# A change to a kernel

A Trainium2 kernel in raw Bass. Each change is traced through the code before it is run; then its result is given, and at the end why.

## The inputs

The reference program's inputs, by name, type and shape:

~~~text
x: float32 [2, 512, 512]
ctx_512: float32 [2, 1024, 128]
g_xattn: float32 [1]
g_ffn: float32 [1]
L0_xattn_Wq: float32 [2048, 512]
L0_xattn_w_kc_q: float32 [16, 128, 384]
L0_xattn_w_kc_kv: float32 [16, 128, 128]
L0_xattn_W_qr: float32 [16, 384, 64]
L0_xattn_W_kr: float32 [16, 128, 64]
L0_xattn_Wo: float32 [512, 2048]
L0_ffn_w1: float32 [2048, 512]
L0_ffn_g1: float32 [512]
L0_ffn_w2: float32 [2048, 512]
L0_ffn_g2: float32 [512]
L0_ffn_w3: float32 [512, 2048]
L0_ffn_g3: float32 [2048]
~~~

## The kernel

This version passes the check below. Parts that the changes do not touch are left out, as marked.

~~~python
from contextlib import ExitStack
import numpy as np
import concourse.bass as bass
from concourse import mybir
ALU = mybir.AluOpType
ACT = mybir.ActivationFunctionType
F32 = mybir.dt.float32
F32R = mybir.dt.float32r
BF16 = mybir.dt.bfloat16
FP8 = mybir.dt.float8e4
I32 = mybir.dt.int32
AX_X = mybir.AxisListType.X
P = 128
BATCH, SEQ, DIM = 2, 512, 512
LCTX, DC = 1024, 128
HEADS, HK, DCQ, R = 16, 128, 384, 64
FF = 2048
TOK = BATCH * SEQ
TT = TOK // P
ST = SEQ // P
LT = LCTX // P
DT = DIM // P
QT = DCQ // P
PAIRS = HEADS // 2
UNITS = 2 * HEADS
NF = 512
WPARTS = 4
WHALF = FF // 2
LN_EPS = 1e-05
RMS_EPS = 1e-08
QMAX = 127.0
MAGIC = 1.5 * 2.0 ** 23
ATANH_HALF = 0.5493061443340549
SCORE_STEP = {0: 0, 1: 1, 3: 2, 4: 3}
EXP_STEP = {s + 1: t for s, t in SCORE_STEP.items()}
INV_STEP = {s + 2: t for s, t in SCORE_STEP.items()}
PV_STEP = [[(1, 6)], [(1, 7)], [], [(0, 0), (0, 1)], [(0, 2)], [(0, 3)], [(0, 4)], [(0, 5)]]
ET_RING = 4
CTX_STEP = 2
WEIGHT_STEPS = {0: (3,), 1: (4,), 3: (0, 3, 6, 7)}
SIDE_STEPS = [(0, 1, 2, 4, 5, 6, 7), (1, 2, 3, 5, 6, 7), (0, 1, 2, 4, 5, 6, 7), (2, 5)]
# ... lines 42 to 53 left out
PROLOGUE_TASKS = [("m",), ("a",), ("k", 0, 0), ("k", 0, 1), ("q", 0), ("k", 1, 0), ("k", 1, 1)]
def orders(first, last):
    seq = [t for w in range(4) for _, t in sorted(side_tasks(w, first, last).items())]
    skip = ST if first else 0
    return {t: i + skip for i, t in enumerate(seq)}
ORDER = {"first": orders(True, False), "mid": orders(False, False), "last": orders(False, True)}
SIDE_PER_PAIR = len(ORDER["mid"])
SIDE_BASE = len(PROLOGUE_TASKS) - ST
HI_KINDS = ("q", "k", "b")
HI_ORDER = {v: {t: i for i, t in enumerate([t for t in o if t[0] in HI_KINDS])} for v, o in ORDER.items()}
HI_PER_PAIR = len(HI_ORDER["mid"])
HI_BASE = sum(t[0] in HI_KINDS for t in PROLOGUE_TASKS)
def side_index(p, variant, task):
    return SIDE_PER_PAIR * p + (SIDE_BASE + ORDER[variant][task])
def hi_index(p, variant, task):
    return HI_PER_PAIR * p + (HI_BASE + HI_ORDER[variant][task])
LN_VAR_DONE = 3
ROPE_DONE = 5
def build(nc, A):
    with ExitStack() as ctx:
        def sb(name, shape, dt=F32):
            return ctx.enter_context(nc.sbuf_tensor(name, shape, dt))
        def pst(name, shape, dt=F32):
            return ctx.enter_context(nc.psum_tensor(name, shape, dt))
        def sem(name):
            return ctx.enter_context(nc.semaphore(name))
# ... lines 80 to 82 left out
        wq8 = sb("wq8", [P, 3 * WPARTS, FF], FP8)
        E = sb("E", [P, 2, ST, LCTX])
# ... lines 85 to 90 left out
        g_tanh = small[:, 59:61]
# ... lines 92 to 100 left out
        def sa(name, shape, dt=F32):
            return att.enter_context(nc.sbuf_tensor(name, shape, dt))
# ... lines 103 to 130 left out
        qn12 = sb("qn12", [P, 2, 2, DIM], BF16)
        q12T = sb("q12T", [P, 2, 2, DT, P], BF16)
        y_f = sb("y_f", [P, 2, DIM])
        yg = sb("yg", [P, 2, 2, DIM])
        junk = sb("junk", [P, FF + DIM])
        sil = sb("sil", [P, 2, NF])
        h_f = sb("h_f", [P, 2, FF])
        hg = sb("hg", [P, 2, FF])
        qn3 = sb("qn3", [P, 2, FF], BF16)
        q3T = sb("q3T", [P, 2, FF // P, P], BF16)
        identb = sb("identb", [P, P], BF16)
        fs = sb("fs", [P, 128])
        f_atanh = fs[:, 0:3]
        f_scr = fs[:, 3:21]
        f_w127 = fs[:, 21:24]
        y_ms = fs[:, 24:26]
        y_rms = fs[:, 26:28]
        y_am = fs[:, 28:32]
        y_fac = fs[:, 32:36]
        y_deq = fs[:, 36:40]
        h_ms = fs[:, 40:42]
        h_rms = fs[:, 42:44]
        h_am4 = fs[:, 44:52]
        h_am = fs[:, 52:54]
        h_fac = fs[:, 54:56]
        h_deq = fs[:, 56:58]
        magic = fs[:, 58:59]
        f_mhalf = fs[:, 59:61]
        ln2_mv = fs[:, 64:80].rearrange("p (t c) -> p t c", c=2)
        ln2_rstd = fs[:, 80:88]
        ln2_eps = fs[:, 88:96]
        g_bc = E[:, 0, :, :].rearrange("p a b -> p (a b)")
        g12 = g_bc[:, 0:2 * DIM].rearrange("p (k d) -> p k d", k=2)
        g3 = g_bc[:, 2 * DIM:2 * DIM + FF]
# ... lines 165 to 167 left out
        ps_side = pst("ps_side", [P, NF])
        ps_s4 = ps_s[:, :, :].rearrange("p a (b c) -> p (a b) c", c=NF)
# ... lines 170 to 175 left out
        ld_qw, ld_kr, ld_bw, ld_g = (sem(n) for n in ("ld_qw", "ld_kr", "ld_bw", "ld_g"))
# ... lines 177 to 182 left out
        side_done, side_hi, side_freed = sem("side_done"), sem("side_hi"), sem("side_freed")
# ... lines 184 to 188 left out
        pool_passed, pe_passed = sem("pool_passed"), sem("pe_passed")
# ... lines 190 to 196 left out
        LAST_SIDE = SIDE_PER_PAIR * 7 + SIDE_BASE + len(ORDER["last"])
        def is0(p):
            return isinstance(p, int) and p == 0
        def next_unit(p, w):
            return (p, w + 1) if w < 3 else (p + 1, 0)
        def keys_index(p, variant, w):
            nw = (w + 1) % 4
            if nw == 1:
                if is0(p):
                    return len(PROLOGUE_TASKS) - 1
                return SIDE_PER_PAIR * p + (SIDE_BASE - SIDE_PER_PAIR + ORDER["mid"][("k", 1, 1)])
            return side_index(p, variant, ("k", 3, 1) if nw == 3 else ("q", nw // 2))
        y_ready, yg_ready, yam_ready, yms_ready, yms_scaled, yrms_ready, yfac_chain, q12_ready = (
            sem(n) for n in ("y_ready", "yg_ready", "yam_ready", "yms_ready", "yms_scaled", "yrms_ready",
                             "yfac_chain", "q12_ready"))
        t12_done, q12T_ready, gate_done, up_done, sil_done, h_done, hg_done, ham_ready = (
            sem(n) for n in ("t12_done", "q12T_ready", "gate_done", "up_done", "sil_done", "h_done", "hg_done",
                             "ham_ready"))
        hms_ready, hms_scaled, hrms_ready, hfac_chain, hround_done, q3_ready, t3_done, q3T_ready = (
            sem(n) for n in ("hms_ready", "hms_scaled", "hrms_ready", "hfac_chain", "hround_done", "q3_ready",
                             "t3_done", "q3T_ready"))
        mm3_done, out_done, stored, ffn_chain, atanh_dve, atanh_act, ln2_var, ln2_done = (
            sem(n) for n in ("mm3_done", "out_done", "stored", "ffn_chain", "atanh_dve", "atanh_act", "ln2_var",
                             "ln2_done"))
        HC = FF // NF
        YCH, HCH = 4, 4
        def ffn_steps(step, loop):
            step(-1, 1, prep=True)
            step(0, 0, mm=True, prep=True)
            step(1, 1, mm=True, prep=True, quant=True)
            step(2, 0, mm=True, prep=True, quant=True, out=True)
            with loop(1, 3) as j:
                for k in (1, 2):
                    step(2 * j + k, k % 2, mm=True, prep=True, quant=True, out=True)
            step(7, 1, mm=True, quant=True, out=True)
            step(8, 0, quant=True, out=True)
            step(9, 1, out=True)
        def x_tile(t):
            return x_sb[:, bass.ds(t, 1), :].rearrange("p o d -> p (o d)")
        def ffn_sp(sp):
            sp.wait_ge(et_done, LT * (UNITS - 1))
            sp.dma_start(g12[:, 0, :], A["g1"].partition_broadcast(P)).then_inc(ld_g, 16)
            sp.dma_start(g12[:, 1, :], A["g2"].partition_broadcast(P)).then_inc(ld_g, 16)
            sp.dma_start(g3, A["g3"].partition_broadcast(P)).then_inc(ld_g, 16)
            with sp.Fori(0, TT) as t:
                sp.wait_ge(out_done, t + 1)
                sp.dma_start(out_dram[:, bass.ds(t, 1), :], x_sb[:, bass.ds(t, 1), :]).then_inc(stored, 16)
            sp.wait_ge(stored, 16 * TT)
        def ffn_pool(pool):
            pool.wait_ge(ln2_var, 1)
            nc.gpsimd.tensor_tensor(ln2_rstd, ln2_eps, minus_half, ALU.pow).then_inc(ln2_done, 1)
            def inv_root(ms, scaled_sem, ready_sem, n, out, t):
                pool.sem_inc(pool_passed, 1)
                nc.gpsimd.tensor_scalar(ms, ms, 1.0 / n, RMS_EPS, ALU.mult, ALU.add).then_inc(scaled_sem, 1)
                pool.wait_ge(scaled_sem, t + 1)
                nc.gpsimd.tensor_tensor(out, ms, minus_half[:, 0:1], ALU.pow).then_inc(ready_sem, 1)
            def step(t, k, mm=False, prep=False, quant=False, out=False):
                for c in range(HC if mm else 1):
                    if mm:
                        cols = slice(c * NF, (c + 1) * NF)
                        if c == 0:
                            pool.wait_ge(ld_g, 48)
                            if not (isinstance(t, int) and t < 2):
                                pool.wait_ge(q3_ready, t - 1)
                        pool.wait_ge(h_done, 4 * t + (c + 1))
                        nc.gpsimd.tensor_tensor(hg[:, k, cols], h_f[:, k, cols], g3[:, cols], ALU.mult).then_inc(hg_done, 1)
                    if prep and c == 0:
                        pool.wait_ge(yms_ready, t + 2)
                        inv_root(y_ms[:, 1 - k:2 - k], yms_scaled, yrms_ready, DIM, y_rms[:, 1 - k:2 - k], t + 1)
                if mm:
                    pool.wait_ge(hms_ready, t + 1)
                    inv_root(h_ms[:, k:k + 1], hms_scaled, hrms_ready, FF, h_rms[:, k:k + 1], t)
            ffn_steps(step, pool.Fori)
        def ffn_pe(pe):
            pe.wait_ge(w_taken, 48)
            t12 = ps_ctx[:, :].bitcast(BF16).rearrange("p (i c s) -> p i c s", i=2, c=DT)
            t3 = ps_et[:, :, :].rearrange("p a b -> p (a b)").bitcast(BF16).rearrange("p (a c s) -> p a c s", a=2, c=8)
            def step(t, k, mm=False, prep=False, quant=False, out=False):
                for c in range(HC if mm else 0):
                    cols = slice(c * NF, (c + 1) * NF)
                    pe.wait_ge(q12T_ready, t + 1)
                    if not (isinstance(t, int) and t == 0 and c < 2):
                        pe.wait_ge(h_done, 4 * t + (c - 1))
                    pe.sem_inc(pe_passed, 1)
                    for i, done in ((0, gate_done), (1, up_done)):
                        for d in range(DT):
                            last = nc.tensor.matmul(ps_s4[:, 2 * i + c % 2, :], q12T[:, k, i, d, :],
                                                    wq8[:, DT * i + d, cols], start=(d == 0), stop=(d == DT - 1))
                        last.then_inc(done, 1)
                if prep:
                    pe.wait_ge(q12_ready, t + 2)
                    if not (isinstance(t, int) and t < 0):
                        pe.wait_ge(q12T_ready, t + 1)
                    for i in range(2):
                        for d in range(DT):
                            last = nc.tensor.transpose(t12[:, i, d, :], qn12[:, 1 - k, i, d * P:(d + 1) * P], identb[:, :])
                    last.then_inc(t12_done, 1)
                if out:
                    pe.wait_ge(q3_ready, t - 1)
                    if not (isinstance(t, int) and t < 3):
                        pe.wait_ge(q3T_ready, 2 * t - 4)
                    for a in range(2):
                        for c in range(8):
                            last = nc.tensor.transpose(t3[:, a, c, :], qn3[:, k, (8 * a + c) * P:(8 * a + c + 1) * P], identb[:, :])
                        last.then_inc(t3_done, 1)
                    pe.wait_ge(q3T_ready, 2 * t - 2)
                    if not (isinstance(t, int) and t < 3):
                        pe.wait_ge(out_done, t - 2)
                    pe.sem_inc(pe_passed, 1)
                    for f in range(FF // P):
                        last = nc.tensor.matmul(ps_side[:, :], q3T[:, k, f, :], wq8[:, 2 * DT + f // 4, (f % 4) * NF:(f % 4 + 1) * NF],
                                                start=(f == 0), stop=(f == FF // P - 1))
                    last.then_inc(mm3_done, 1)
            ffn_steps(step, pe.Fori)
        def ffn_act(act):
            act.wait_ge(atanh_dve, 4)
            nc.scalar.activation(f_scr[:, 3:6], f_scr[:, 0:3], ACT.Ln).then_inc(atanh_act, 1)
            act.wait_ge(atanh_dve, 5)
            nc.scalar.activation(f_scr[:, 6:9], f_atanh, ACT.Tanh).then_inc(atanh_act, 1)
            t12 = ps_ctx[:, :].bitcast(BF16)
            t3 = ps_et[:, :, :].rearrange("p a b -> p (a b)").bitcast(BF16).rearrange("p (a c) -> p a c", a=2)
            def step(t, k, mm=False, prep=False, quant=False, out=False):
                def silu(c):
                    act.wait_ge(gate_done, 4 * t + (c + 1))
                    nc.scalar.activation(sil[:, c % 2, :], ps_s4[:, c % 2, :], ACT.Silu,
                                         scale=y_deq[:, 2 * k:2 * k + 1]).then_inc(sil_done, 1)
                if mm:
                    silu(0)
                if prep:
                    if not (isinstance(t, int) and t < 0):
                        act.wait_ge(yms_ready, t + 1)
                    act.wait_ge(y_ready, t + 2)
                    nc.scalar.activation(junk[:, FF:], y_f[:, 1 - k, :], ACT.Square,
                                         accum_out=y_ms[:, 1 - k:2 - k]).then_inc(yms_ready, 1)
                if mm:
                    silu(1)
                    silu(2)
                if quant:
                    act.wait_ge(hfac_chain, HCH * t)
                    nc.scalar.activation(hg[:, 1 - k, :], hg[:, 1 - k, :], ACT.Identity, bias=magic,
                                         scale=h_fac[:, 1 - k:2 - k]).then_inc(hround_done, 1)
                if mm:
                    silu(3)
                if prep:
                    act.wait_ge(t12_done, t + 2)
                    copy_act(q12T[:, 1 - k, :, :, :].rearrange("p i c s -> p (i c s)"), t12).then_inc(q12T_ready, 1)
                if out:
                    for a in range(2):
                        act.wait_ge(t3_done, 2 * t + (a - 3))
                        copy_act(q3T[:, k, 8 * a:8 * a + 8, :].rearrange("p c s -> p (c s)"), t3[:, a, :]).then_inc(q3T_ready, 1)
                if mm:
                    if not (isinstance(t, int) and t < 1):
                        act.wait_ge(hms_ready, t)
                    act.wait_ge(h_done, 4 * t + 4)
                    nc.scalar.activation(junk[:, 0:FF], h_f[:, k, :], ACT.Square, accum_out=h_ms[:, k:k + 1]).then_inc(hms_ready, 1)
            ffn_steps(step, act.Fori)
        def ffn_dve(dve):
            count = [0]
            def link(ins):
                count[0] += 1
                ins.then_inc(ffn_chain, 1)
                dve.wait_ge(ffn_chain, count[0])
            one_m, arg = f_scr[:, 9:12], f_scr[:, 0:3]
            nc.vector.tensor_copy(identb[:, :], ident[:, :])
# ... lines 361 to 365 left out
            nc.vector.tensor_scalar(f_scr[:, 15:18], w_mean, 1.0, None, ALU.add).then_inc(atanh_dve, 1)
            dve.wait_ge(atanh_dve, 3)
            nc.vector.tensor_tensor(arg, f_scr[:, 15:18], f_scr[:, 12:15], ALU.mult).then_inc(atanh_dve, 1)
            for t in range(TT):
                last = nc.vector.bn_stats(ln_st[:, t, :], x_sb[:, t, :])
# ... lines 371 to 373 left out
            link(last)
            nc.vector.tensor_scalar(ln2_eps, ln2_mv[:, :, 1], LN_EPS, None, ALU.add).then_inc(ln2_var, 1)
            dve.wait_ge(atanh_act, 1)
            nc.vector.tensor_scalar(f_atanh, f_scr[:, 3:6], 0.5, None, ALU.mult).then_inc(atanh_dve, 1)
            link(nc.vector.tensor_tensor(f_scr[:, 15:18], f_scr[:, 15:18], one_m, ALU.mult))
            link(nc.vector.reciprocal(f_scr[:, 12:15], f_scr[:, 15:18]))
            dve.wait_ge(atanh_act, 2)
            link(nc.vector.tensor_tensor(f_scr[:, 6:9], w_mean, f_scr[:, 6:9], ALU.subtract))
            link(nc.vector.tensor_tensor(f_scr[:, 6:9], f_scr[:, 6:9], f_scr[:, 12:15], ALU.mult))
            link(nc.vector.tensor_tensor(f_atanh, f_atanh, f_scr[:, 6:9], ALU.add))
            link(nc.vector.tensor_scalar(f_atanh, f_atanh, 1.0 / QMAX, None, ALU.mult))
            link(nc.vector.tensor_scalar(f_w127, f_atanh, g_tanh[:, 1:2], None, ALU.mult))
            dve.wait_ge(ln2_done, 1)
            dve.wait_ge(ld_g, 48)
            def step(t, k, mm=False, prep=False, quant=False, out=False):
                n = 1 - k
                def product(c):
                    cols = slice(c * NF, (c + 1) * NF)
                    if c == 0 and not (isinstance(t, int) and t < 2):
                        dve.wait_ge(hms_ready, t - 1)
                        dve.wait_ge(hg_done, 4 * t - 4)
                    dve.wait_ge(up_done, 4 * t + (c + 1))
                    dve.wait_ge(sil_done, 4 * t + (c + 1))
                    nc.vector.scalar_tensor_tensor(h_f[:, k, cols], ps_s4[:, 2 + c % 2, :], y_deq[:, 2 * k + 1:2 * k + 2],
                                                   sil[:, c % 2, :], ALU.mult, ALU.mult).then_inc(h_done, 1)
                def chunk_max(c):
                    dve.wait_ge(hg_done, 4 * t + (c + 1))
                    nc.vector.tensor_reduce(h_am4[:, 4 * k + c:4 * k + c + 1], hg[:, k, c * NF:(c + 1) * NF], AX_X,
                                            ALU.max, apply_absolute_value=True).then_inc(ham_ready, 1)
                def prep_norm():
                    if not (isinstance(t, int) and t < 1):
                        dve.wait_ge(yms_ready, t)
                    nc.vector.tensor_scalar(y_f[:, n, :], x_tile(t + 1), fs[:, bass.ds(2 * t + 66, 1)],
                                            fs[:, bass.ds(t + 81, 1)], ALU.subtract, ALU.mult).then_inc(y_ready, 1)
                    dve.wait_ge(y_ready, t + 2)
                    nc.vector.tensor_tensor(yg[:, n, 0, :], y_f[:, n, :], g12[:, 0, :], ALU.mult)
                    nc.vector.tensor_tensor(yg[:, n, 1, :], y_f[:, n, :], g12[:, 1, :], ALU.mult).then_inc(yg_ready, 1)
                    dve.wait_ge(yg_ready, t + 2)
                    nc.vector.tensor_reduce(y_am[:, 2 * n:2 * n + 2], yg[:, n, :, :], AX_X, ALU.max,
                                            apply_absolute_value=True).then_inc(yam_ready, 1)
                def scales(am, rms, fac, deq, weight, chain, at):
                    def chained(i, ins):
                        ins.then_inc(chain, 1)
                        dve.wait_ge(chain, at + (i + 1))
                    chained(0, nc.vector.tensor_scalar(am, am, rms, 1e-4, ALU.mult, ALU.max))
                    chained(1, nc.vector.reciprocal(fac, am))
                    nc.vector.tensor_tensor(deq, am, weight, ALU.mult)
                    chained(2, nc.vector.tensor_scalar(fac, fac, rms, QMAX, ALU.mult, ALU.mult))
                def prep_quant():
                    dve.wait_ge(yrms_ready, t + 2)
                    dve.wait_ge(yam_ready, t + 2)
                    if not (isinstance(t, int) and t < 1):
                        dve.wait_ge(h_done, 4 * t)
                    scales(y_am[:, 2 * n:2 * n + 2], y_rms[:, n:n + 1], y_fac[:, 2 * n:2 * n + 2], y_deq[:, 2 * n:2 * n + 2],
                           f_atanh[:, 0:2], yfac_chain, YCH * t + YCH)
                    for i in range(2):
                        last = nc.vector.tensor_scalar(yg[:, n, i, :], yg[:, n, i, :], y_fac[:, 2 * n + i:2 * n + i + 1], MAGIC,
                                                       ALU.mult, ALU.add)
                    last.then_inc(yfac_chain, 1)
                    dve.wait_ge(yfac_chain, YCH * t + 2 * YCH)
                    nc.vector.tensor_scalar(qn12[:, n, :, :], yg[:, n, :, :], MAGIC, QMAX, ALU.subtract, ALU.min)\
                        .then_inc(q12_ready, 1)
                if mm:
                    product(0)
                if prep:
                    prep_norm()
                if mm:
                    product(1)
                    chunk_max(0)
                if quant:
                    dve.wait_ge(hrms_ready, t)
                    dve.wait_ge(ham_ready, 4 * t)
                    if not (isinstance(t, int) and t < 3):
                        dve.wait_ge(out_done, t - 2)
                    nc.vector.tensor_reduce(h_am[:, n:n + 1], h_am4[:, 4 * n:4 * n + 4], AX_X, ALU.max).then_inc(hfac_chain, 1)
                    dve.wait_ge(hfac_chain, HCH * t - (HCH - 1))
                    scales(h_am[:, n:n + 1], h_rms[:, n:n + 1], h_fac[:, n:n + 1], h_deq[:, n:n + 1], f_w127[:, 2:3],
                           hfac_chain, HCH * t - (HCH - 1))
                if mm:
                    product(2)
                    chunk_max(1)
                if prep:
                    prep_quant()
                if mm:
                    product(3)
                    chunk_max(2)
                if quant:
                    dve.wait_ge(hround_done, t)
                    if not (isinstance(t, int) and t < 3):
                        dve.wait_ge(t3_done, 2 * t - 4)
                    nc.vector.tensor_scalar(qn3[:, n, :], hg[:, n, :], MAGIC, QMAX, ALU.subtract, ALU.min).then_inc(q3_ready, 1)
                if mm:
                    chunk_max(3)
                if out:
                    dve.wait_ge(mm3_done, t - 1)
                    x = x_tile(t - 2)
                    nc.vector.scalar_tensor_tensor(x, ps_side[:, :], h_deq[:, k:k + 1], x, ALU.mult, ALU.add).then_inc(out_done, 1)
            ffn_steps(step, dve.Fori)
        def load_qw(sp, p):
            sp.dma_start(wq_s[:, :, :], A["wq"][bass.ds(p, 1)].rearrange("o h k d -> k (o h) d")).then_inc(ld_qw, 16)
            sp.dma_start(wkcq_s[:, :, :, :], A["wkcqT"][bass.ds(p, 1)].rearrange("o q h t k -> q (o h) t k")).then_inc(ld_qw, 16)
            sp.dma_start(wqr_s[:, :, :, :], A["wqr"][bass.ds(p, 1)].rearrange("o q h t r -> q (o h) t r")).then_inc(ld_qw, 16)
        def load_kr(sp, p):
            sp.dma_start(wkr_s[:, :, :], A["wkr"][bass.ds(p, 1)].rearrange("o h d r -> d (o h) r")).then_inc(ld_kr, 16)
        def sp_pair(sp, p, variant, part):
            if variant != "last":
                sp.wait_ge(side_done, 2 if is0(p) else SIDE_PER_PAIR * p + (SIDE_BASE - SIDE_PER_PAIR + ORDER["mid"][("a",)] + 1))
                load_qw(sp, p + 1)
                sp.wait_ge(wk_ready, 2 * p + 2)
# ... lines 483 to 508 left out
        def pool_unit(pool, p, w):
            for t in range(ST):
                e = E[:, w % 2, t, :]
                k = (w % 2) * ST + t
                pool.wait_ge(inv_done, 16 * p + (4 * w + t + 1))
                pool.sem_inc(pool_passed, 1)
                nc.gpsimd.tensor_scalar(e, e, rowinv[:, k:k + 1], 1.0, ALU.mult, ALU.mult).then_inc(scaled, 1)
        def pool_pair(pool, p, last=False):
            for w in range(4 - last):
                pool_unit(pool, *next_unit(p, w))
# ... lines 519 to 534 left out
        def side_matmuls(pe, p, variant, task, at=None):
# ... lines 536 to 674 left out
        def copy_act(out, in_):
            return nc.scalar.activation(out, in_, ACT.Copy)
        def side_high(act, p, variant, task, at=None):
# ... lines 678 to 690 left out
        def wk_high(act, h, ready):
            act.wait_ge(ld_kr, ready)
            copy_act(wk_hi[:, h, :, :], wkr_s[:, h, :].rearrange("p (o r) -> p o r", o=1).broadcast_to([P, 2, R]))\
                .then_inc(wkhi_ready, 1)
        def exp_tile(act, p, w, t):
            act.wait_ge(max_done, 16 * p + (4 * w + t + 1))
            k = (w % 2) * ST + t
            nc.scalar.activation(E[:, w % 2, t, :], ps_s[:, t % 2, :], ACT.Exp, bias=negmax[:, k:k + 1],
                                 accum_out=rowsum[:, k:k + 1]).then_inc(exp_done, 1)
        def ctx_high(act, p, w):
            act.wait_ge(pv_done, 32 * p + (8 * w + 8))
            copy_act(ctx_hi[:, w % 2, :], ps_ctx[:, :]).then_inc(ctxhi_done, 1)
        def sum_half(act, p, g, part):
            j, half = divmod(g, 2)
            if not (is0(p) and g == 0):
                act.wait_ge(w_taken, 6 * p + g)
            act.wait_ge(ld_w[half], 48 * p + 16 * (j + 1))
            at = part * 2 + (8 * j + half)
            nc.scalar.activation(w_neg[:, :], w_stage[:, half, :], ACT.Abs, accum_out=w_sum[:, bass.ds(at, 1)])\
                .then_inc(w_taken, 1)
# ... lines 711 to 763 left out
        def lo_part(out, full, hi):
            return nc.vector.tensor_tensor(out, full, hi.bitcast(F32), ALU.subtract)
        def side_low(dve, p, variant, task, at=None, hi_at=None):
# ... lines 767 to 790 left out
        def wk_low(dve, h, ready):
            dve.wait_ge(wkhi_ready, ready)
            nc.vector.tensor_tensor(wk_lo[:, h, :, :], wkr_s[:, h, :].rearrange("p (o r) -> p o r", o=1).broadcast_to([P, 2, R]),
                                    wk_hi[:, h, :, :].bitcast(F32), ALU.subtract).then_inc(wk_ready, 1)
        def max_tile(dve, p, w, t):
            dve.wait_ge(scores_done, 16 * p + (4 * w + t + 1))
            k = (w % 2) * ST + t
            nc.vector.tensor_reduce(negmax[:, k:k + 1], ps_s[:, t % 2, :], AX_X, ALU.max, negate=True).then_inc(max_done, 1)
        def inv_tile(dve, p, w, t):
            dve.wait_ge(exp_done, 16 * p + (4 * w + t + 1))
            k = (w % 2) * ST + t
            nc.vector.reciprocal(rowinv[:, k:k + 1], rowsum[:, k:k + 1]).then_inc(inv_done, 1)
        def ctx_low(dve, p, w):
            dve.wait_ge(ctxhi_done, 4 * p + (w + 1))
            lo_part(ctx_lo[:, w % 2, :], ps_ctx[:, :], ctx_hi[:, w % 2, :]).then_inc(ctx_done, 1)
        wq8_words = wq8[:, :, :].rearrange("p a b -> p (a b)").bitcast(I32)
        def quant_start(dve, p, g):
            j, half = divmod(g, 2)
            dve.wait_ge(w_taken, 6 * p + g)
            dve.wait_ge(ld_w[half], 48 * p + 16 * (j + 1))
            nc.vector.tensor_scalar(w_neg[:, :], w_stage[:, half, :], w_nthr[:, j:j + 1], None, ALU.is_lt)\
                .then_inc(w_neg_ready, 1)
        def quant_end(dve, p, g, part):
            j, half = divmod(g, 2)
            nc.vector.scalar_tensor_tensor(w_tern[:, :], w_stage[:, half, :], w_thr[:, j:j + 1], w_neg[:, :],
                                           ALU.is_gt, ALU.subtract, saturate=False).then_inc(w_tern_ready, 1)
            dve.wait_ge(w_tern_ready, 6 * p + (g - 24 + 1))
            at = part * (FF // 4) + (j * WPARTS * FF // 4 + half * WHALF // 4)
            nc.vector.tensor_copy(wq8_words[:, bass.ds(at, WHALF // 4)], w_tern[:, :].bitcast(I32)).then_inc(w_taken, 1)
# ... lines 820 to 847 left out
        def _(dve):
            count = [0]
            def link(ins):
                count[0] += 1
                ins.then_inc(dve_pro, 1)
                dve.wait_ge(dve_pro, count[0])
# ... lines 854 to 904 left out
            dve.wait_ge(thr_chain, 1)
            nc.vector.tensor_scalar(w_mean, w_mean, 1.0 / (DIM * FF), None, ALU.mult).then_inc(thr_chain, 1)
            dve.wait_ge(thr_chain, 2)
            nc.vector.tensor_scalar(w_thr, w_mean, RMS_EPS, ATANH_HALF, ALU.add, ALU.mult)
            nc.vector.tensor_scalar(w_nthr, w_mean, RMS_EPS, -ATANH_HALF, ALU.add, ALU.mult).then_inc(thr_chain, 1)
            dve.wait_ge(thr_chain, 3)
            with dve.Fori(4, 7) as p:
# ... lines 912 to 914 left out
            for s in range(ST):
                dve.wait_ge(side_done, LAST_SIDE + s + 1)
                x = x_sb[:, ST + s, :]
                nc.vector.scalar_tensor_tensor(x, ps_side[:, :], g_tanh[:, 0:1], x, ALU.mult, ALU.add).then_inc(side_freed, 1)
            ffn_dve(dve)
def trig_tables():
    inv_freq = (np.float32(1.0) / np.float32(10000.0) ** (np.arange(0, DC, 2, dtype=np.float32) / np.float32(DC))).astype(np.float32)
    freqs = np.arange(LCTX, dtype=np.float32)[:, None] * inv_freq[None, :]
    cos = np.repeat(np.cos(freqs), 2, axis=-1)
    sin = np.repeat(np.sin(freqs), 2, axis=-1)
    sin[:, :DC // 2] *= -1
    return np.stack([cos, sin]).astype(np.float32)
def kernel(**inputs):
# ... lines 928 to 949 left out
    aps = {k[3:]: nc.dram_tensor(k, v.shape, mybir.dt.from_np(v.dtype), kind="ExternalInput").ap() for k, v in arrays.items()}
    aps["out"] = nc.dram_tensor("out", (TOK, DIM), F32, kind="ExternalOutput").ap()
# ... lines 952 to 955 left out
~~~

## The check

Each version is built for the chip and then run in the instruction-level simulator with its race detector on. The run must end, and the outputs must be finite and agree with the reference within bounds. A version can fail by a data race, a semaphore race, a deadlock, NaN or inf, wrong values, a read of memory that it has not written, or a refusal by the build. The simulator fills memory that was never written with NaN and refuses most reads of bytes that still belong to an earlier tile.

## Change 1, to the kernel above

~~~diff
--- before.py
+++ after.py
@@ -158,7 +158,8 @@
         f_mhalf = fs[:, 59:61]
         ln2_mv = fs[:, 64:80].rearrange("p (t c) -> p t c", c=2)
         ln2_rstd = fs[:, 80:88]
-        ln2_eps = fs[:, 88:96]
+        ln2_nbias = fs[:, 88:96]
+        ln2_eps = fs[:, 96:104]
         g_bc = E[:, 0, :, :].rearrange("p a b -> p (a b)")
         g12 = g_bc[:, 0:2 * DIM].rearrange("p (k d) -> p k d", k=2)
         g3 = g_bc[:, 2 * DIM:2 * DIM + FF]
@@ -206,28 +207,32 @@
                     return len(PROLOGUE_TASKS) - 1
                 return SIDE_PER_PAIR * p + (SIDE_BASE - SIDE_PER_PAIR + ORDER["mid"][("k", 1, 1)])
             return side_index(p, variant, ("k", 3, 1) if nw == 3 else ("q", nw // 2))
-        y_ready, yg_ready, yam_ready, yms_ready, yms_scaled, yrms_ready, yfac_chain, q12_ready = (
+        y_ready, yg_ready, yam_ready, yms_ready, yms_scaled, yrms_ready, yfac_chain, q12_ready, ydeq_ready = (
             sem(n) for n in ("y_ready", "yg_ready", "yam_ready", "yms_ready", "yms_scaled", "yrms_ready",
-                             "yfac_chain", "q12_ready"))
+                             "yfac_chain", "q12_ready", "ydeq_ready"))
         t12_done, q12T_ready, gate_done, up_done, sil_done, h_done, hg_done, ham_ready = (
             sem(n) for n in ("t12_done", "q12T_ready", "gate_done", "up_done", "sil_done", "h_done", "hg_done",
                              "ham_ready"))
-        hms_ready, hms_scaled, hrms_ready, hfac_chain, hround_done, q3_ready, t3_done, q3T_ready = (
+        hms_ready, hms_scaled, hrms_ready, hfac_chain, hround_done, q3_ready, t3_done, et_free = (
             sem(n) for n in ("hms_ready", "hms_scaled", "hrms_ready", "hfac_chain", "hround_done", "q3_ready",
-                             "t3_done", "q3T_ready"))
-        mm3_done, out_done, stored, ffn_chain, atanh_dve, atanh_act, ln2_var, ln2_done = (
-            sem(n) for n in ("mm3_done", "out_done", "stored", "ffn_chain", "atanh_dve", "atanh_act", "ln2_var",
-                             "ln2_done"))
+                             "t3_done", "et_free"))
+        hdeq_ready = sem("hdeq_ready")
+        mm3_done, side_read, stored, ffn_chain, atanh_dve, atanh_act, ln2_var, ln2_done, ln2_bias = (
+            sem(n) for n in ("mm3_done", "side_read", "stored", "ffn_chain", "atanh_dve", "atanh_act", "ln2_var",
+                             "ln2_done", "ln2_bias"))
         HC = FF // NF
-        YCH, HCH = 4, 4
+        HCH = 4
+        TURN_AT, T3_AT = 0, (1, 2)
+        SIDE_READ0, ET_FREE0 = 1, 2
         def ffn_steps(step, loop):
-            step(-1, 1, prep=True)
-            step(0, 0, mm=True, prep=True)
-            step(1, 1, mm=True, prep=True, quant=True)
-            step(2, 0, mm=True, prep=True, quant=True, out=True)
+            step(-2, 0, norm=True)
+            step(-1, 1, norm=True, turn=True)
+            step(0, 0, mm=True, norm=True, turn=True)
+            step(1, 1, mm=True, norm=True, turn=True, quant=True)
             with loop(1, 3) as j:
-                for k in (1, 2):
-                    step(2 * j + k, k % 2, mm=True, prep=True, quant=True, out=True)
+                for k in (0, 1):
+                    step(2 * j + k, k, mm=True, norm=True, turn=True, quant=True, out=True)
+            step(6, 0, mm=True, turn=True, quant=True, out=True)
             step(7, 1, mm=True, quant=True, out=True)
             step(8, 0, quant=True, out=True)
             step(9, 1, out=True)
@@ -239,30 +244,34 @@
             sp.dma_start(g12[:, 1, :], A["g2"].partition_broadcast(P)).then_inc(ld_g, 16)
             sp.dma_start(g3, A["g3"].partition_broadcast(P)).then_inc(ld_g, 16)
             with sp.Fori(0, TT) as t:
-                sp.wait_ge(out_done, t + 1)
+                sp.wait_ge(side_read, t + (SIDE_READ0 + 1))
                 sp.dma_start(out_dram[:, bass.ds(t, 1), :], x_sb[:, bass.ds(t, 1), :]).then_inc(stored, 16)
             sp.wait_ge(stored, 16 * TT)
         def ffn_pool(pool):
             pool.wait_ge(ln2_var, 1)
             nc.gpsimd.tensor_tensor(ln2_rstd, ln2_eps, minus_half, ALU.pow).then_inc(ln2_done, 1)
+            pool.wait_ge(ld_g, 48)
             def inv_root(ms, scaled_sem, ready_sem, n, out, t):
                 pool.sem_inc(pool_passed, 1)
                 nc.gpsimd.tensor_scalar(ms, ms, 1.0 / n, RMS_EPS, ALU.mult, ALU.add).then_inc(scaled_sem, 1)
                 pool.wait_ge(scaled_sem, t + 1)
                 nc.gpsimd.tensor_tensor(out, ms, minus_half[:, 0:1], ALU.pow).then_inc(ready_sem, 1)
-            def step(t, k, mm=False, prep=False, quant=False, out=False):
+            def step(t, k, mm=False, norm=False, turn=False, quant=False, out=False):
                 for c in range(HC if mm else 1):
                     if mm:
                         cols = slice(c * NF, (c + 1) * NF)
-                        if c == 0:
-                            pool.wait_ge(ld_g, 48)
-                            if not (isinstance(t, int) and t < 2):
-                                pool.wait_ge(q3_ready, t - 1)
+                        if c == 0 and not (isinstance(t, int) and t < 2):
+                            pool.wait_ge(q3_ready, t - 1)
                         pool.wait_ge(h_done, 4 * t + (c + 1))
                         nc.gpsimd.tensor_tensor(hg[:, k, cols], h_f[:, k, cols], g3[:, cols], ALU.mult).then_inc(hg_done, 1)
-                    if prep and c == 0:
-                        pool.wait_ge(yms_ready, t + 2)
-                        inv_root(y_ms[:, 1 - k:2 - k], yms_scaled, yrms_ready, DIM, y_rms[:, 1 - k:2 - k], t + 1)
+                    if norm and c == 0:
+                        if not (isinstance(t, int) and t < 0):
+                            pool.wait_ge(q12_ready, t + 1)
+                        pool.wait_ge(y_ready, t + 3)
+                        for i in range(2):
+                            nc.gpsimd.tensor_tensor(yg[:, k, i, :], y_f[:, k, :], g12[:, i, :], ALU.mult).then_inc(yg_ready, 1)
+                        pool.wait_ge(yms_ready, t + 3)
+                        inv_root(y_ms[:, k:k + 1], yms_scaled, yrms_ready, DIM, y_rms[:, k:k + 1], t + 2)
                 if mm:
                     pool.wait_ge(hms_ready, t + 1)
                     inv_root(h_ms[:, k:k + 1], hms_scaled, hrms_ready, FF, h_rms[:, k:k + 1], t)
@@ -271,37 +280,38 @@
             pe.wait_ge(w_taken, 48)
             t12 = ps_ctx[:, :].bitcast(BF16).rearrange("p (i c s) -> p i c s", i=2, c=DT)
             t3 = ps_et[:, :, :].rearrange("p a b -> p (a b)").bitcast(BF16).rearrange("p (a c s) -> p a c s", a=2, c=8)
-            def step(t, k, mm=False, prep=False, quant=False, out=False):
-                for c in range(HC if mm else 0):
-                    cols = slice(c * NF, (c + 1) * NF)
-                    pe.wait_ge(q12T_ready, t + 1)
-                    if not (isinstance(t, int) and t == 0 and c < 2):
-                        pe.wait_ge(h_done, 4 * t + (c - 1))
-                    pe.sem_inc(pe_passed, 1)
-                    for i, done in ((0, gate_done), (1, up_done)):
-                        for d in range(DT):
-                            last = nc.tensor.matmul(ps_s4[:, 2 * i + c % 2, :], q12T[:, k, i, d, :],
-                                                    wq8[:, DT * i + d, cols], start=(d == 0), stop=(d == DT - 1))
-                        last.then_inc(done, 1)
-                if prep:
-                    pe.wait_ge(q12_ready, t + 2)
-                    if not (isinstance(t, int) and t < 0):
+            def step(t, k, mm=False, norm=False, turn=False, quant=False, out=False):
+                for c in range(HC):
+                    if mm:
+                        cols = slice(c * NF, (c + 1) * NF)
                         pe.wait_ge(q12T_ready, t + 1)
-                    for i in range(2):
-                        for d in range(DT):
-                            last = nc.tensor.transpose(t12[:, i, d, :], qn12[:, 1 - k, i, d * P:(d + 1) * P], identb[:, :])
-                    last.then_inc(t12_done, 1)
+                        if not (isinstance(t, int) and t == 0 and c < 2):
+                            pe.wait_ge(h_done, 4 * t + (c - 1))
+                        pe.sem_inc(pe_passed, 1)
+                        for i, done in ((0, gate_done), (1, up_done)):
+                            for d in range(DT):
+                                last = nc.tensor.matmul(ps_s4[:, 2 * i + c % 2, :], q12T[:, k, i, d, :],
+                                                        wq8[:, DT * i + d, cols], start=(d == 0), stop=(d == DT - 1))
+                            last.then_inc(done, 1)
+                    if turn and c == TURN_AT:
+                        pe.wait_ge(q12_ready, t + 2)
+                        if not (isinstance(t, int) and t < 0):
+                            pe.wait_ge(q12T_ready, t + 1)
+                        for i in range(2):
+                            for d in range(DT):
+                                last = nc.tensor.transpose(t12[:, i, d, :], qn12[:, 1 - k, i, d * P:(d + 1) * P], identb[:, :])
+                        last.then_inc(t12_done, 1)
+                    if out and c in T3_AT:
+                        a = T3_AT.index(c)
+                        if a == 0:
+                            pe.wait_ge(q3_ready, t - 1)
+                        pe.wait_ge(et_free, 2 * t + (a - 5 + ET_FREE0))
+                        for b in range(8):
+                            last = nc.tensor.transpose(t3[:, a, b, :], qn3[:, k, (8 * a + b) * P:(8 * a + b + 1) * P], identb[:, :])
+                        last.then_inc(t3_done, 1)
                 if out:
-                    pe.wait_ge(q3_ready, t - 1)
-                    if not (isinstance(t, int) and t < 3):
-                        pe.wait_ge(q3T_ready, 2 * t - 4)
-                    for a in range(2):
-                        for c in range(8):
-                            last = nc.tensor.transpose(t3[:, a, c, :], qn3[:, k, (8 * a + c) * P:(8 * a + c + 1) * P], identb[:, :])
-                        last.then_inc(t3_done, 1)
-                    pe.wait_ge(q3T_ready, 2 * t - 2)
-                    if not (isinstance(t, int) and t < 3):
-                        pe.wait_ge(out_done, t - 2)
+                    pe.wait_ge(et_free, 2 * t + (ET_FREE0 - 2))
+                    pe.wait_ge(side_read, t + (SIDE_READ0 - 2))
                     pe.sem_inc(pe_passed, 1)
                     for f in range(FF // P):
                         last = nc.tensor.matmul(ps_side[:, :], q3T[:, k, f, :], wq8[:, 2 * DT + f // 4, (f % 4) * NF:(f % 4 + 1) * NF],
@@ -313,37 +323,39 @@
             nc.scalar.activation(f_scr[:, 3:6], f_scr[:, 0:3], ACT.Ln).then_inc(atanh_act, 1)
             act.wait_ge(atanh_dve, 5)
             nc.scalar.activation(f_scr[:, 6:9], f_atanh, ACT.Tanh).then_inc(atanh_act, 1)
+            act.wait_ge(ln2_bias, 1)
             t12 = ps_ctx[:, :].bitcast(BF16)
             t3 = ps_et[:, :, :].rearrange("p a b -> p (a b)").bitcast(BF16).rearrange("p (a c) -> p a c", a=2)
-            def step(t, k, mm=False, prep=False, quant=False, out=False):
-                def silu(c):
-                    act.wait_ge(gate_done, 4 * t + (c + 1))
-                    nc.scalar.activation(sil[:, c % 2, :], ps_s4[:, c % 2, :], ACT.Silu,
-                                         scale=y_deq[:, 2 * k:2 * k + 1]).then_inc(sil_done, 1)
-                if mm:
-                    silu(0)
-                if prep:
+            def step(t, k, mm=False, norm=False, turn=False, quant=False, out=False):
+                if norm:
                     if not (isinstance(t, int) and t < 0):
-                        act.wait_ge(yms_ready, t + 1)
-                    act.wait_ge(y_ready, t + 2)
-                    nc.scalar.activation(junk[:, FF:], y_f[:, 1 - k, :], ACT.Square,
-                                         accum_out=y_ms[:, 1 - k:2 - k]).then_inc(yms_ready, 1)
-                if mm:
-                    silu(1)
-                    silu(2)
+                        act.wait_ge(yg_ready, 2 * t + 2)
+                    nc.scalar.activation(y_f[:, k, :], x_tile(t + 2), ACT.Identity, bias=fs[:, bass.ds(t + 90, 1)],
+                                         scale=fs[:, bass.ds(t + 82, 1)]).then_inc(y_ready, 1)
+                for c in range(HC):
+                    if mm:
+                        if c == 0:
+                            act.wait_ge(ydeq_ready, t + 1)
+                        act.wait_ge(gate_done, 4 * t + (c + 1))
+                        nc.scalar.activation(sil[:, c % 2, :], ps_s4[:, c % 2, :], ACT.Silu,
+                                             scale=y_deq[:, 2 * k:2 * k + 1]).then_inc(sil_done, 1)
+                    if norm and c == 0:
+                        if not (isinstance(t, int) and t < -1):
+                            act.wait_ge(yms_ready, t + 2)
+                        act.wait_ge(y_ready, t + 3)
+                        nc.scalar.activation(junk[:, FF:], y_f[:, k, :], ACT.Square,
+                                             accum_out=y_ms[:, k:k + 1]).then_inc(yms_ready, 1)
+                    if turn and c == TURN_AT:
+                        act.wait_ge(t12_done, t + 2)
+                        copy_act(q12T[:, 1 - k, :, :, :].rearrange("p i c s -> p (i c s)"), t12).then_inc(q12T_ready, 1)
+                    if out and c in T3_AT:
+                        a = T3_AT.index(c)
+                        act.wait_ge(t3_done, 2 * t + (a - 3))
+                        copy_act(q3T[:, k, 8 * a:8 * a + 8, :].rearrange("p c s -> p (c s)"), t3[:, a, :]).then_inc(et_free, 1)
                 if quant:
                     act.wait_ge(hfac_chain, HCH * t)
                     nc.scalar.activation(hg[:, 1 - k, :], hg[:, 1 - k, :], ACT.Identity, bias=magic,
                                          scale=h_fac[:, 1 - k:2 - k]).then_inc(hround_done, 1)
-                if mm:
-                    silu(3)
-                if prep:
-                    act.wait_ge(t12_done, t + 2)
-                    copy_act(q12T[:, 1 - k, :, :, :].rearrange("p i c s -> p (i c s)"), t12).then_inc(q12T_ready, 1)
-                if out:
-                    for a in range(2):
-                        act.wait_ge(t3_done, 2 * t + (a - 3))
-                        copy_act(q3T[:, k, 8 * a:8 * a + 8, :].rearrange("p c s -> p (c s)"), t3[:, a, :]).then_inc(q3T_ready, 1)
                 if mm:
                     if not (isinstance(t, int) and t < 1):
                         act.wait_ge(hms_ready, t)
@@ -377,15 +389,15 @@
             nc.vector.tensor_scalar(f_atanh, f_scr[:, 3:6], 0.5, None, ALU.mult).then_inc(atanh_dve, 1)
             link(nc.vector.tensor_tensor(f_scr[:, 15:18], f_scr[:, 15:18], one_m, ALU.mult))
             link(nc.vector.reciprocal(f_scr[:, 12:15], f_scr[:, 15:18]))
+            dve.wait_ge(ln2_done, 1)
+            nc.vector.scalar_tensor_tensor(ln2_nbias, ln2_mv[:, :, 0], -1.0, ln2_rstd, ALU.mult, ALU.mult).then_inc(ln2_bias, 1)
             dve.wait_ge(atanh_act, 2)
             link(nc.vector.tensor_tensor(f_scr[:, 6:9], w_mean, f_scr[:, 6:9], ALU.subtract))
             link(nc.vector.tensor_tensor(f_scr[:, 6:9], f_scr[:, 6:9], f_scr[:, 12:15], ALU.mult))
             link(nc.vector.tensor_tensor(f_atanh, f_atanh, f_scr[:, 6:9], ALU.add))
             link(nc.vector.tensor_scalar(f_atanh, f_atanh, 1.0 / QMAX, None, ALU.mult))
             link(nc.vector.tensor_scalar(f_w127, f_atanh, g_tanh[:, 1:2], None, ALU.mult))
-            dve.wait_ge(ln2_done, 1)
-            dve.wait_ge(ld_g, 48)
-            def step(t, k, mm=False, prep=False, quant=False, out=False):
+            def step(t, k, mm=False, norm=False, turn=False, quant=False, out=False):
                 n = 1 - k
                 def product(c):
                     cols = slice(c * NF, (c + 1) * NF)
@@ -400,74 +412,74 @@
                     dve.wait_ge(hg_done, 4 * t + (c + 1))
                     nc.vector.tensor_reduce(h_am4[:, 4 * k + c:4 * k + c + 1], hg[:, k, c * NF:(c + 1) * NF], AX_X,
                                             ALU.max, apply_absolute_value=True).then_inc(ham_ready, 1)
-                def prep_norm():
-                    if not (isinstance(t, int) and t < 1):
-                        dve.wait_ge(yms_ready, t)
-                    nc.vector.tensor_scalar(y_f[:, n, :], x_tile(t + 1), fs[:, bass.ds(2 * t + 66, 1)],
-                                            fs[:, bass.ds(t + 81, 1)], ALU.subtract, ALU.mult).then_inc(y_ready, 1)
-                    dve.wait_ge(y_ready, t + 2)
-                    nc.vector.tensor_tensor(yg[:, n, 0, :], y_f[:, n, :], g12[:, 0, :], ALU.mult)
-                    nc.vector.tensor_tensor(yg[:, n, 1, :], y_f[:, n, :], g12[:, 1, :], ALU.mult).then_inc(yg_ready, 1)
-                    dve.wait_ge(yg_ready, t + 2)
-                    nc.vector.tensor_reduce(y_am[:, 2 * n:2 * n + 2], yg[:, n, :, :], AX_X, ALU.max,
-                                            apply_absolute_value=True).then_inc(yam_ready, 1)
-                def scales(am, rms, fac, deq, weight, chain, at):
+                def scales(am, rms, fac, chain, at):
                     def chained(i, ins):
                         ins.then_inc(chain, 1)
                         dve.wait_ge(chain, at + (i + 1))
                     chained(0, nc.vector.tensor_scalar(am, am, rms, 1e-4, ALU.mult, ALU.max))
                     chained(1, nc.vector.reciprocal(fac, am))
-                    nc.vector.tensor_tensor(deq, am, weight, ALU.mult)
-                    chained(2, nc.vector.tensor_scalar(fac, fac, rms, QMAX, ALU.mult, ALU.mult))
-                def prep_quant():
-                    dve.wait_ge(yrms_ready, t + 2)
-                    dve.wait_ge(yam_ready, t + 2)
-                    if not (isinstance(t, int) and t < 1):
-                        dve.wait_ge(h_done, 4 * t)
-                    scales(y_am[:, 2 * n:2 * n + 2], y_rms[:, n:n + 1], y_fac[:, 2 * n:2 * n + 2], y_deq[:, 2 * n:2 * n + 2],
-                           f_atanh[:, 0:2], yfac_chain, YCH * t + YCH)
+                    ins = nc.vector.tensor_scalar(fac, fac, rms, QMAX, ALU.mult, ALU.mult)
+                    chained(2, ins)
+                def norm_max():
+                    dve.wait_ge(yg_ready, 2 * t + 6)
+                    nc.vector.tensor_reduce(y_am[:, 2 * k:2 * k + 2], yg[:, k, :, :], AX_X, ALU.max,
+                                            apply_absolute_value=True).then_inc(yam_ready, 1)
+                def norm_quant():
+                    dve.wait_ge(yrms_ready, t + 3)
+                    dve.wait_ge(yam_ready, t + 3)
+                    scales(y_am[:, 2 * k:2 * k + 2], y_rms[:, k:k + 1], y_fac[:, 2 * k:2 * k + 2], yfac_chain, 4 * t + 8)
                     for i in range(2):
-                        last = nc.vector.tensor_scalar(yg[:, n, i, :], yg[:, n, i, :], y_fac[:, 2 * n + i:2 * n + i + 1], MAGIC,
+                        last = nc.vector.tensor_scalar(yg[:, k, i, :], yg[:, k, i, :], y_fac[:, 2 * k + i:2 * k + i + 1], MAGIC,
                                                        ALU.mult, ALU.add)
                     last.then_inc(yfac_chain, 1)
-                    dve.wait_ge(yfac_chain, YCH * t + 2 * YCH)
-                    nc.vector.tensor_scalar(qn12[:, n, :, :], yg[:, n, :, :], MAGIC, QMAX, ALU.subtract, ALU.min)\
+                    dve.wait_ge(yfac_chain, 4 * t + 12)
+                    if not (isinstance(t, int) and t < 0):
+                        dve.wait_ge(t12_done, t + 1)
+                    nc.vector.tensor_scalar(qn12[:, k, :, :], yg[:, k, :, :], MAGIC, QMAX, ALU.subtract, ALU.min)\
                         .then_inc(q12_ready, 1)
+                def norm_deq():
+                    if mm:
+                        dve.wait_ge(h_done, 4 * t + 4)
+                    nc.vector.tensor_tensor(y_deq[:, 2 * k:2 * k + 2], y_am[:, 2 * k:2 * k + 2], f_atanh[:, 0:2], ALU.mult)\
+                        .then_inc(ydeq_ready, 1)
                 if mm:
+                    if not (isinstance(t, int) and t < 0):
+                        dve.wait_ge(ydeq_ready, t + 1)
                     product(0)
-                if prep:
-                    prep_norm()
+                if norm:
+                    norm_max()
                 if mm:
                     product(1)
                     chunk_max(0)
                 if quant:
                     dve.wait_ge(hrms_ready, t)
                     dve.wait_ge(ham_ready, 4 * t)
-                    if not (isinstance(t, int) and t < 3):
-                        dve.wait_ge(out_done, t - 2)
                     nc.vector.tensor_reduce(h_am[:, n:n + 1], h_am4[:, 4 * n:4 * n + 4], AX_X, ALU.max).then_inc(hfac_chain, 1)
                     dve.wait_ge(hfac_chain, HCH * t - (HCH - 1))
-                    scales(h_am[:, n:n + 1], h_rms[:, n:n + 1], h_fac[:, n:n + 1], h_deq[:, n:n + 1], f_w127[:, 2:3],
-                           hfac_chain, HCH * t - (HCH - 1))
+                    scales(h_am[:, n:n + 1], h_rms[:, n:n + 1], h_fac[:, n:n + 1], hfac_chain, HCH * t - (HCH - 1))
+                    if not (isinstance(t, int) and t < 2):
+                        dve.wait_ge(side_read, t + (SIDE_READ0 - 2))
+                    nc.vector.tensor_tensor(h_deq[:, n:n + 1], h_am[:, n:n + 1], f_w127[:, 2:3], ALU.mult).then_inc(hdeq_ready, 1)
                 if mm:
                     product(2)
                     chunk_max(1)
-                if prep:
-                    prep_quant()
+                if norm:
+                    norm_quant()
                 if mm:
                     product(3)
                     chunk_max(2)
+                if norm:
+                    norm_deq()
                 if quant:
                     dve.wait_ge(hround_done, t)
-                    if not (isinstance(t, int) and t < 3):
-                        dve.wait_ge(t3_done, 2 * t - 4)
                     nc.vector.tensor_scalar(qn3[:, n, :], hg[:, n, :], MAGIC, QMAX, ALU.subtract, ALU.min).then_inc(q3_ready, 1)
                 if mm:
                     chunk_max(3)
                 if out:
                     dve.wait_ge(mm3_done, t - 1)
+                    dve.wait_ge(hdeq_ready, t - 1)
                     x = x_tile(t - 2)
-                    nc.vector.scalar_tensor_tensor(x, ps_side[:, :], h_deq[:, k:k + 1], x, ALU.mult, ALU.add).then_inc(out_done, 1)
+                    nc.vector.scalar_tensor_tensor(x, ps_side[:, :], h_deq[:, k:k + 1], x, ALU.mult, ALU.add).then_inc(side_read, 1)
             ffn_steps(step, dve.Fori)
         def load_qw(sp, p):
             sp.dma_start(wq_s[:, :, :], A["wq"][bass.ds(p, 1)].rearrange("o h k d -> k (o h) d")).then_inc(ld_qw, 16)
@@ -915,7 +927,9 @@
             for s in range(ST):
                 dve.wait_ge(side_done, LAST_SIDE + s + 1)
                 x = x_sb[:, ST + s, :]
-                nc.vector.scalar_tensor_tensor(x, ps_side[:, :], g_tanh[:, 0:1], x, ALU.mult, ALU.add).then_inc(side_freed, 1)
+                nc.vector.scalar_tensor_tensor(x, ps_side[:, :], g_tanh[:, 0:1], x, ALU.mult, ALU.add)\
+                    .then_inc(side_freed if s < ST - 1 else side_read, 1)
+            dve.sem_inc(et_free, ET_FREE0)
             ffn_dve(dve)
 def trig_tables():
     inv_freq = (np.float32(1.0) / np.float32(10000.0) ** (np.arange(0, DC, 2, dtype=np.float32) / np.float32(DC))).astype(np.float32)
~~~

### Trace

1. The diff, hunk by hunk.
   - `fs`: `ln2_nbias` takes 88:96 and `ln2_eps` moves to 96:104.
   - Semaphores: `ydeq_ready`, `hdeq_ready` and `ln2_bias` are new. `et_free` replaces `q3T_ready`, and `side_read` replaces `out_done`.
   - `ffn_steps`: prep splits into norm (tile t+2) and turn (tile t+1). The loop covers t = 2..5, and step 6 is peeled.
   - SP waits on `side_read`.
   - Pool takes the `yg` products and waits for `ld_g` once.
   - PE places the turn at c=0 and the t3 halves at c=1 and c=2.
   - ACT writes `y_f` by Identity and reorders its copies.
   - DVE writes `ln2_nbias`, loses the norm and `yg` products, and splits out the deq writes. The `t3_done` wait and the early `out_done` wait go.
   - The last attention residual increments `side_read`, and a `sem_inc` of 2 goes to `et_free`.

2. New columns. `fs` is `[P, 128]`, so 96:104 fits, and the printed views end at 96. At t=-2 ACT reads `bass.ds(t + 90, 1)` = 88 and `bass.ds(t + 82, 1)` = 80. At t=5 it reads 95 and 87. DVE writes `ln2_nbias` after `ln2_done` 1, and the mean comes from before `link(last)`. The result is x*rstd - mean*rstd, the same normalisation. ScalarE takes `[P,1]` scale and bias operands, so the operands are legal.

3. Startup. ACT increments `atanh_act` to 2 before its `ln2_bias` wait. DVE increments `ln2_bias` before waiting for `atanh_act` 2. Pool's `ln2_done` precedes its `ld_g` wait. There is no cycle.

4. Coverage. Norm steps -2..5 make tiles 0..7, turn steps -1..6 make tiles 0..7, mm runs 0..7, quant 1..8 and out 2..9. Parity: norm at t writes slot k = t%2, turn at t reads slot 1-k for tile t+1, and mm reads slot k. The slots match.

5. `y_f`. `y_ready` reaches t+3 after step t, which Pool and Square wait for. Before rewriting slot k, ACT waits for `yg_ready` 2t+2. Two increments per tile bring the value to 2(t-2)+6 = 2t+2 after step t-2, so Pool's reads are finished. ACT's own Square of tile t is covered by the `yms_ready` t+2 wait of step t-1. At step 0, step -1 has already waited for 1.

6. `yg`, `y_rms` and `y_ms`. Pool waits for `q12_ready` t+1 before writing `yg[k]`; step t-2 gives exactly t+1 (t=0: 1, t=5: 6). That also follows DVE's read of `y_rms`. Could Square overwrite `y_ms[k]` while Pool still reads it? The `yg_ready` wait alone would allow this, since Pool issues `inv_root` after the products. At t=0 and later, however, ACT has first waited for `ydeq_ready` t+1, whose write follows DVE's wait for `yrms_ready` t+1. That orders Pool's pow first. Steps -2 and -1 use fresh slots.

7. `yfac_chain`. At t=-2 the base is 0, the waits are 1, 2, 3, then 4. At t=3 the base is 20, then 21, 22, 23 and 24. Each tile adds four, as before. `qn12[k]` waits for `t12_done` t+1: the turn of tile t in step t-1 is number t+1. PE waits for `q12_ready` t+2 for tile t+1, quantised in step t-1.

8. `y_deq`. `norm_deq` waits for `h_done` 4t+4, that is product 3 of tile t, which itself follows the last silu through `sil_done`. Both old readers are therefore done. The new value gives `ydeq_ready` t+3, and step t+2 waits for t+3 on ACT and DVE. The value read is `y_am` after `chained(0)`, as the old deq did.

9. `q12T` and t12. ACT overwrites slot 1-k after `t12_done` t+2. The PE matmuls of tile t-1 precede those transposes, and the Trainium skill's TensorE page states that MATMULs complete in program order. PE waits for `q12T_ready` t+1 before rewriting `ps_ctx`.

10. `et_free`. The prologue gives 2. At t=2, PE waits for 1 and 2, then for 4 before mm3, and ACT's two copies make 4. At t=3 the waits are 3 and 4, then 6. At t=9 they are 15 and 16, then 18 = 2 + 2*8. Two engines increment this semaphore. Could one wait be met by either? ACT's first increment needs `t3_done` 1, which needs PE past `et_free` 1, which needs the DVE increment of 2. The increments are therefore ordered. Each half is 8*128 bf16 = 2048 bytes, one bank, so PE writing half 1 does not meet ACT reading half 0.

11. `side_read`. The prologue gives 1, and out at step s brings it to s. mm3 at t waits for t-1: 1 at t=2, 2 at t=3, 8 at t=9. SP waits for t+2: tile 0 needs 2 and tile 7 needs 9, both reached. `h_deq[n]` at quant t was last read by out at t-1, value t-1, and that is the wait. `hdeq_ready` t-1 at out matches quant t-1's count.

12. Removed `t3_done` wait before `qn3[n]`. Quant t overwrites the slot that the transposes of step t-1 read. DVE finished out at t-1 after `mm3_done` t-2. On PE, mm3 of step t-1 comes after those transposes and completes after them. At t=3 this is `mm3_done` 1 from step 2. The wait was redundant. Moving `out_done` below the `h_am` writes leaves `h_am` itself: its older deq read is closed by the `hdeq_ready` wait of step t-1.

13. `side_freed` loses its fourth increment. The unseen lines of `side_matmuls`, `pe_last_out` and `ffn_dve` may wait on it, so this cannot be settled there. In the printed lines nothing waits for the final count, and the first FFN write to `ps_side` now waits for `side_read` 1.

14. Cycle check at middle t=3.
   - PE c=0 needs `q12T_ready` 4 and `h_done` 11. Its turn needs `q12_ready` 5 from step 2. c=1 needs `h_done` 12. t3 half 0 needs `q3_ready` 2 from step 2.
   - ACT runs silu 0, Square, t12 copy, silu 1, copy 0, silu 2, copy 1, silu 3, then hround at `hfac_chain` 12.
   - DVE's `norm_max` needs Pool's `yg`, which needs `h_done` 13, `y_ready` 6 and `q12_ready` 4. DVE reaches `hfac_chain` 12 before product 2.
   - PE c=3 needs `h_done` 14, which is product 1. Product 3 follows `norm_quant`, which needs Square from c=0. `hround_done` 3 is asked for after product 3, when ACT can supply it.
   - mm3 needs `et_free` 6 and `side_read` 2. Nothing points backward.
   Steps 8 and 9 run only T3 and hround on ACT, and `q3_ready` 7 and 8 come from steps 7 and 8.

15. First writes by a new engine. ACT's `y_f` and Pool's `yg` may lie on old attention bytes. ACT starts after `ln2_bias`, which follows DVE's waits for all `side_done` counts, and Pool's products follow `y_ready`. ACT's read of `x_sb` follows the residual writes and `bn_stats` in the same way. The added `sem_inc` guards nothing by itself, since t3's first write also needs `q3_ready` 1, far later.

16. Weighing. Every printed count closes, including the register trip t=2 that lost its special guards (`hms_ready` 1, `hg_done` 4, `q3_ready` 1). The riskiest new access is ACT's rewrite of `y_ms[k]` against Pool's pow, closed by `act.wait_ge(ydeq_ready, t + 1)`. The remaining doubt is an unseen wait on the fourth `side_freed`. The forecast is a pass.

Verdict before the run: it passes the check (chance of passing: 86 in 100).

### Result

The version passed the check.

## Why change 1 passed

A near version failed with a data race:

~~~text
RaceCondition: Single-core race (core 0)
READ(fs) without proper synchronization with prior op WRITE(fs) which is DVE instruction #915, but this READ is only synchronized with DVE instructions through #914.
Prior Instruction I-6449 : DVE TensorTensor out=[dt.float32@fs_set+36:[[128, 128], [1, 2]]] in=[dt.float32@fs_set+28:[[128, 128], [1, 2]], dt.float32@fs_set:[[128, 128], [1, 2]]] op=AluOpType.mult  update:S[ydeq_ready]++1
Current Instruction I-4840 : ACT Activation wait:S[gate_done]>=1 out=[dt.float32@sil_set:[[1024, 128], [1, 512]]] in=[dt.float32@ps_s_set:[[2048, 128], [1, 512]], 0, dt.float32@fs_set+36:[[128, 128], [1, 1]], 0] func=ActivationFunctionType.Silu  update:S[sil_done]++1
~~~

From that version to this one:

~~~diff
--- before.py
+++ after.py
@@ -306,5 +306,5 @@
                         if a == 0:
                             pe.wait_ge(q3_ready, t - 1)
-                        pe.wait_ge(et_free, 2 * t + (a - 3 + ET_FREE0))
+                        pe.wait_ge(et_free, 2 * t + (a - 5 + ET_FREE0))
                         for b in range(8):
                             last = nc.tensor.transpose(t3[:, a, b, :], qn3[:, k, (8 * a + b) * P:(8 * a + b + 1) * P], identb[:, :])
@@ -335,4 +335,6 @@
                 for c in range(HC):
                     if mm:
+                        if c == 0:
+                            act.wait_ge(ydeq_ready, t + 1)
                         act.wait_ge(gate_done, 4 * t + (c + 1))
                         nc.scalar.activation(sil[:, c % 2, :], ps_s4[:, c % 2, :], ACT.Silu,
~~~

The easiest place to break was `y_deq`. In the earlier kernel `scales` wrote it before the instruction that increments `q12_ready`, so the path `q12_ready`, transpose, `q12T` copy, `gate_done` carried that write to Silu. The change moves it into `norm_deq`, after `norm_quant`, so that path no longer proves it. Two waits replace that order: `act.wait_ge(ydeq_ready, t + 1)` at c=0 and DVE's own wait before `product(0)`. Step t-2 brings `ydeq_ready` to (t-2)+3 = t+1, so the count is exact. In the other direction, `dve.wait_ge(h_done, 4 * t + 4)` holds the rewrite until both readers finish.

The near version lacked ACT's wait. Its message shows this: the Silu waiting for `gate_done` 1 reads `fs_set+36`, `y_deq` of slot 0, synchronised with DVE only through #914, while #915, the multiply that increments `ydeq_ready`, writes it. The rule is in the message: a read must be synchronised with the write itself, not with an earlier instruction of that engine.

The other edit matters separately. With `a - 3`, PE at t=2, a=0 would wait for `et_free` 3 when only 2 exist, and the third comes from an ACT copy behind that transpose. That stall was not run; `a - 5` asks for 1.

On a chip. No chip run of this version is shown, and a pass in the simulator leaves that open.

The trace in hindsight. The forecast was right. Step 8 decided it: writer, both readers and the count t+3 are traced, and step 10 recounts `et_free` correctly. Step 5 says "the `yms_ready` t+2 wait of step t-1"; in step t-1 that wait asks for t+1, which is also the count of tile t's Square, so the closure stands. Step 16 says trip t=2 "lost its special guards (`hms_ready` 1, `hg_done` 4, `q3_ready` 1)"; those exceptions test `t < 2`, so t=2 already made these waits before the change. For t=2 the exceptions really dropped tested `t < 3`, on `q3T_ready`, `t3_done` and `out_done`. Step 13 rested on left-out lines; the pass settles its doubt about the fourth `side_freed` for the simulator.

To carry over. When a write moves past the instruction whose increment used to publish it, follow each reader's wait back to the last DVE instruction it proves, and require in every reading engine a wait or an explicit drain that covers the moved write.
